# Start-up weight loading split in two stages, with the last step's softmax row sums and the PE order of the attention steps rearranged

A Trainium2 kernel in raw Bass, reviewed for correctness before it was run.

## The reference

~~~python
import numpy as np
import jax
import jax.numpy as jnp
def _softmax(x, axis=-1):
    return jax.nn.softmax(x, axis=axis)
def _gelu(x):
    return jax.nn.gelu(x, approximate=True)
def _silu(x):
    return jax.nn.silu(x)
def _sigmoid(x):
    return jax.nn.sigmoid(x)
def _layernorm(x, axis=-1, eps=1e-05):
    m = jnp.mean(x, axis=axis, keepdims=True)
    v = jnp.var(x, axis=axis, keepdims=True)
    return (x - m) / jnp.sqrt(v + eps)
def _scatter_add(tgt, idx, src, axis=0):
    return tgt.at[idx].add(src)
def _segment_sum(src, seg, n):
    return jax.ops.segment_sum(src, seg, n)
kernel_name = 'mk_adj_resnorm_d2_adj_r2_78f50d'
def setup_inputs(seed: int=0):
    np.random.seed(seed)
    _w = jnp.asarray
    def _rec_inputs():
        import jax
        import jax.numpy as jnp
        _gk = jax.random.key(seed)
        x = -0.0002928 + 1 * jax.random.normal(jax.random.fold_in(_gk, 1), (16, 512, 256), jnp.float32)
        _w = (1.0 + jnp.arange(512, dtype=jnp.float32)) ** (-0.5)
        _w = _w / _w.mean()
        _pij = jnp.clip(0.03125 * _w[:, None] * _w[None, :], 0.0, 1.0)
        _a = jax.random.uniform(jax.random.fold_in(_gk, 2), (16, 512, 512)) < _pij
        adj = _a.astype(jnp.int32)
        return (x, adj)
    x, adj = _rec_inputs()
    def _L0_gnn_setup():
        import jax, jax.numpy as jnp
        import numpy as np
        ALPHA = 0.2
        def _leaky(x):
            return jnp.where(x >= 0, x, ALPHA * x)
        key = jax.random.key(seed)
        k1, k2, k3, k4 = jax.random.split(key, 4)
        B, N, F_in, F_out = (4, 1024, 256, 256)
        h = jax.random.normal(k1, (B, N, F_in), dtype=jnp.float32)
        W = jax.random.normal(k2, (F_in, F_out), dtype=jnp.float32) * 0.05
        a = jax.random.normal(k3, (2 * F_out, 1), dtype=jnp.float32) * 0.05
        adj = jax.random.randint(k4, (B, N, N), 0, 2, dtype=jnp.int32)
        return {'h': h, 'W': W, 'a': a, 'adj': adj}
    _L0_gnn_all = _L0_gnn_setup()
    _L0_gnn_in = {k: v for k, v in _L0_gnn_all.items() if k in ('W', 'a')}
    del _L0_gnn_all
    def _L1_gnn_setup():
        import jax, jax.numpy as jnp
        import numpy as np
        B, N, H, NH = (8, 512, 256, 8)
        DK = H // NH
        key = jax.random.key(seed)
        ks = jax.random.split(key, 6)
        x = jax.random.normal(ks[0], (B, N, H), dtype=jnp.float32)
        adj = jax.random.randint(ks[1], (B, N, N), 0, 2, dtype=jnp.int32)
        adj = jnp.maximum(adj, jnp.eye(N, dtype=jnp.int32)[None])
        s = 1.0 / np.sqrt(H)
        Wq = jax.random.normal(ks[2], (H, H), dtype=jnp.float32) * s
        Wk = jax.random.normal(ks[3], (H, H), dtype=jnp.float32) * s
        Wv = jax.random.normal(ks[4], (H, H), dtype=jnp.float32) * s
        Wg = jax.random.normal(ks[5], (H, 2 * H), dtype=jnp.float32) * (1.0 / np.sqrt(2 * H))
        bg = jnp.zeros((H,), dtype=jnp.float32)
        return {'x': x, 'adj': adj, 'Wq': Wq, 'Wk': Wk, 'Wv': Wv, 'Wg': Wg, 'bg': bg}
    _L1_gnn_all = _L1_gnn_setup()
    _L1_gnn_in = {k: v for k, v in _L1_gnn_all.items() if k in ('Wq', 'Wk', 'Wv', 'Wg', 'bg')}
    del _L1_gnn_all
    return {'x': x, 'adj': adj, 'L0_gnn_W': _L0_gnn_in['W'], 'L0_gnn_a': _L0_gnn_in['a'], 'L1_gnn_Wq': _L1_gnn_in['Wq'], 'L1_gnn_Wk': _L1_gnn_in['Wk'], 'L1_gnn_Wv': _L1_gnn_in['Wv'], 'L1_gnn_Wg': _L1_gnn_in['Wg'], 'L1_gnn_bg': _L1_gnn_in['bg']}
def reference(x, adj, L0_gnn_W, L0_gnn_a, L1_gnn_Wq, L1_gnn_Wk, L1_gnn_Wv, L1_gnn_Wg, L1_gnn_bg):
    import jax
    import jax.numpy as jnp
    def _L0_gnn_ref(h, W, a, adj):
        import jax, jax.numpy as jnp
        import numpy as np
        ALPHA = 0.2
        def _leaky(x):
            return jnp.where(x >= 0, x, ALPHA * x)
        F_out = W.shape[1]
        Wh = jnp.matmul(h, W)
        Wh_sg = jax.lax.stop_gradient(Wh)
        a1 = a[:F_out, 0]
        a2 = a[F_out:, 0]
        s_i = Wh_sg @ a1
        s_j = Wh_sg @ a2
        e = _leaky(s_i[:, :, None] + s_j[:, None, :])
        e = jnp.where(adj > 0, e, jnp.float32(-9000000000000000.0))
        attention = jax.nn.softmax(e, axis=1)
        h_prime = jnp.einsum('bij,bjf->bif', attention, Wh)
        return _leaky(h_prime)
    def _L1_gnn_ref(x, adj, Wq, Wk, Wv, Wg, bg):
        import jax, jax.numpy as jnp
        import numpy as np
        B, N, H, NH = (8, 512, 256, 8)
        DK = H // NH
        b, n, h = x.shape
        q = (x @ Wq.T).reshape(b, n, NH, DK)
        k = (x @ Wk.T).reshape(b, n, NH, DK)
        v = (x @ Wv.T).reshape(b, n, NH, DK)
        scores = jnp.einsum('bqhd,bkhd->bhqk', q, k) / jnp.sqrt(jnp.float32(DK))
        mask = (adj != 0)[:, None, :, :]
        scores = jnp.where(mask, scores, -jnp.inf)
        attn = jax.nn.softmax(scores, axis=-1)
        c = jnp.einsum('bhqk,bkhd->bqhd', attn, v).reshape(b, n, h)
        gate = jax.nn.sigmoid(jnp.concatenate([c, x], axis=2) @ Wg.T + bg)
        return gate * x + (1.0 - gate) * c
    x = _layernorm(x + _L0_gnn_ref(x, L0_gnn_W, L0_gnn_a, adj), axis=-1)
    x = _layernorm(x + _L1_gnn_ref(x, adj, L1_gnn_Wq, L1_gnn_Wk, L1_gnn_Wv, L1_gnn_Wg, L1_gnn_bg), axis=-1)
    return x
_drawn_inputs = setup_inputs
def setup_inputs(seed=0):
    import zlib
    import numpy as np
    out = dict(_drawn_inputs(seed))
    spreads = {'L1_gnn_bg': (0.0, 0.49)}
    factors = {}
    for name, (base, spread) in spreads.items():
        noise = np.random.default_rng([zlib.crc32(name.encode()), seed]).standard_normal(out[name].shape)
        drawn = base * np.exp(spread * noise) if base else spread * noise
        out[name] = jnp.asarray(drawn.astype(out[name].dtype))
    for name, factor in factors.items():
        out[name] = (out[name] * factor).astype(out[name].dtype)
    return out
~~~

## The kernel before

This version passed the check below.

Parts that the change does not touch are left out, as marked.

~~~python
from contextlib import ExitStack
import concourse.bass as bass
from concourse import mybir
ALU = mybir.AluOpType
ACT = mybir.ActivationFunctionType
F32 = mybir.dt.float32
F32R = mybir.dt.float32r
BF16 = mybir.dt.bfloat16
I32 = mybir.dt.int32
P = 128
B, N, H, NH = 16, 512, 256, 8
DK = H // NH
NT = N // P
CT = H // P
GROUPS, GH = 2, 4
ALPHA = 0.2
EPS = 1e-5
SCALE = float(DK) ** -0.5
MASKED = -float(2 ** 53)
EMPTY = MASKED / 2
CONSTS = 2
S_TILES = GH * NT
ST_TILES = GH
# ... lines 24 to 39 left out
def gnn_kernel(nc, x, adj, w0, a_row, wqT, wkT, wvT, wgT, bg, out):
    with ExitStack() as ctx:
        def sb(name, shape, dt=F32):
            return ctx.enter_context(nc.sbuf_tensor(name, shape, dt))
        def psum(name, shape):
            return ctx.enter_context(nc.psum_tensor(name, shape, F32))
        def sem(name):
            return ctx.enter_context(nc.semaphore(name))
# ... lines 48 to 83 left out
        a2_row = sb("a2_row", [P, H])
        half_bg = sb("half_bg", [P, CT])
        ident = sb("ident", [P, P])
        ident_bf = sb("ident_bf", [P, P], BF16)
        ones32 = sb("ones32", [P, DK])
        minus_half = sb("minus_half", [P, NT])
        s_j = sb("s_j", [P, NT])
# ... lines 91 to 100 left out
        stats1 = sb("stats1", [P, NT, 6])
        mv1 = sb("mv1", [P, NT, 2])
        var1 = sb("var1", [P, NT])
        rstd1 = sb("rstd1", [P, NT])
        rstd1f = sb("rstd1f", [P, NT])
        shift1 = sb("shift1", [P, NT])
        row_max = sb("row_max", [P, GROUPS, S_TILES])
        neg_parts = sb("neg_parts", [P, GROUPS, 2 * S_TILES])
        max_rows = sb("max_rows", [2 * S_TILES, GROUPS, P])
        nonempty = sb("nonempty", [P, NT])
        inv_nonempty = sb("inv_nonempty", [P, NT])
        row_flag = sb("row_flag", [P, 2, NT])
        weights_loaded = sem("weights_loaded")
        consts_made = sem("consts_made")
        ident_steps = sem("ident_steps")
        weights_hi = sem("weights_hi")
        weights_ready = sem("weights_ready")
        adj_loaded = sem("adj_loaded")
        x_loaded = sem("x_loaded")
        adj_coded = sem("adj_coded")
        xT_ready = sem("xT_ready")
        x_hi_ready = sem("x_hi_ready")
        x_split = sem("x_split")
        s_i_ready = sem("s_i_ready")
        wh_ready = sem("wh_ready")
# ... lines 126 to 191 left out
        def in_register(eng, value):
            return value if isinstance(value, int) else eng.to_reg(value)
        def run(engine_step, eng):
            for t in range(4):
# ... lines 196 to 200 left out
                engine_step(Step(t))
        def split_product(pe, ps, parts, w_cols, x_cols):
            (w_hi, w_lo), (x_hi_, x_lo_) = parts
            last = None
            for ct in range(CT):
                for n, (w, xx) in enumerate(((w_hi, x_hi_), (w_lo, x_hi_), (w_hi, x_lo_))):
                    last = pe.matmul(ps, w_cols(w, ct), x_cols(xx, ct), start=(ct == 0 and n == 0),
                                     stop=(ct == CT - 1 and n == 2))
            return last
        block = ctx.enter_context(nc.Block())
        @block.sync
        def _(sp):
            sp.dma_start(work_a[:, 0, :], w0).then_inc(weights_loaded, 16)
            sp.dma_start(work_a[:, 1, :], wqT).then_inc(weights_loaded, 16)
            sp.dma_start(work_a[:, 2, :], wkT).then_inc(weights_loaded, 16)
            sp.dma_start(work_a[:, 3, :], wvT).then_inc(weights_loaded, 16)
            sp.dma_start(work_b[:, 0, :], wgT[1]).then_inc(weights_loaded, 16)
            sp.dma_start(wgc.rearrange("p c f -> p (c f)"), wgT[0]).then_inc(weights_loaded, 16)
            sp.dma_start(work_b[:, 1, 0:H], a_row[0:1, :].broadcast_to([P, H])).then_inc(weights_loaded, 16)
            sp.dma_start(a2_row[:], a_row[1:2, :].broadcast_to([P, H])).then_inc(weights_loaded, 16)
            sp.dma_start(half_bg[:], bg).then_inc(weights_loaded, 16)
            def number(batch):
                value = batch.count(1, 0)
                return value if isinstance(value, int) else sp.compute_val(value)
            def load_adj(n):
                sp.dma_start(adj_in[:], adj[bass.ds(n, 1)].rearrange("b (t p) k -> p (b t) k", p=P)
                             ).then_inc(adj_loaded, 16)
            def load_x(n):
                sp.dma_start(x_in[:], x[bass.ds(n, 1)].rearrange("b (t p) f -> p (b t) f", p=P)
                             ).then_inc(x_loaded, 16)
            def stack_heads(hh, work, stack, places):
                for part, row in places:
                    sp.dma_start(stack[row:row + 32, 2 * hh:2 * hh + 2, :].bitcast(F32),
                                 work[32 * hh:32 * hh + 32, part:part + 2, :]).then_inc(stacked[hh], 16)
            q_places, k_hi_places, k_lo_places = ((0, 0), (2, 32), (0, 64)), ((0, 0), (0, 32)), ((2, 64),)
            def place_max_rows(batch, g):
                copied = in_register(sp, batch.count(2, g + 1))
                used = in_register(sp, batch.back(1).count(32, 16 * (g + 1))) if batch.back(1) else None
                sp.wait_ge(consts_made, CONSTS)
                sp.wait_ge(max_rows_copied, copied)
                if batch.back(1):
                    sp.wait_ge(st_ready, used)
                for r in range(2):
                    dst = q_stack[96 + r:97 + r, GH * g:GH * g + GH, :].bitcast(F32)
                    sp.dma_start(dst.rearrange("r s (t q) -> r (s t) q", q=P),
                                 max_rows[S_TILES * r:S_TILES * r + S_TILES, g, :]
                                 ).then_inc(max_rows_loaded[g], 16)
            def step(st):
                f, b, c = st.f, st.b, st.c
                if b:
                    place_max_rows(b, 0)
                    place_max_rows(b, 1)
                if st.first:
                    load_adj(0)
                    load_x(0)
                    sp.wait_ge(adj_coded, 1)
                    load_adj(1)
                if st.after_next:
                    following = number(st.after_next)
                    coded = in_register(sp, st.next.count(1, 1))
                    sp.wait_ge(consts_made, CONSTS)
                    sp.wait_ge(adj_coded, coded)
                    load_adj(following)
                if st.next:
                    following = number(st.next)
                    added = in_register(sp, f.count(2, 2))
                    sp.wait_ge(consts_made, CONSTS)
                    sp.wait_ge(res0_added, added)
                    load_x(following)
                if f:
                    q_done, k_done = in_register(sp, f.count(2, 2)), in_register(sp, f.count(2, 2))
                    scored = in_register(sp, b.count(32, 16)) if b else None
                    sp.wait_ge(consts_made, CONSTS)
                    sp.wait_ge(q_split, q_done)
                    if b:
                        sp.wait_ge(st_ready, scored)
                    for hh in (0, 1):
                        stack_heads(hh, work_a, q_stack, q_places)
                    sp.wait_ge(consts_made, CONSTS)
                    sp.wait_ge(k_hi_ready, k_done)
                    stack_heads(0, work_b, k_stack, k_hi_places)
                    sp.wait_ge(consts_made, CONSTS)
                    sp.wait_ge(k_split, k_done)
# ... lines 284 to 304 left out
        def _(pe):
            def score_tiles(batch, g, first, count):
                for i in range(first, first + count):
                    s, qt, n = GH * g + i // NT, i % NT, S_TILES * g + i
# ... lines 309 to 312 left out
                    pe.matmul(s_ps[:, n % 2, :], q_stack[0:96, s, qt * P:(qt + 1) * P], k_stack[0:96, s, :],
                              start=True, stop=True).then_inc(s_ready, 1)
            def st_pair(batch, par, k):
                u = k // 2
                g, kt = u // NT, u % NT
                if k % (2 * NT) == 0:
                    pe.wait_ge(max_rows_loaded[g], batch.count(32, 32))
                for h4 in (2 * (k % 2), 2 * (k % 2) + 1):
                    s, n = GH * g + h4, GH * u + h4
                    if n >= 2 or batch.back(1):
                        pe.wait_ge(probs_ready, batch.count(32, n - 1))
                    pe.matmul(st_ps[:, n % 2, :], ident_bf[:], mask_k[:, par, kt, :], start=True, stop=False)
                    pe.matmul(st_ps[:, n % 2, :], k_stack[0:98, s, kt * P:(kt + 1) * P], q_stack[0:98, s, :],
                              start=False, stop=True).then_inc(st_ready, 1)
            def attend_values(batch, par, u):
                g, kt = u // NT, u % NT
                pe.wait_ge(probs_ready, batch.count(32, GH * (u + 1)))
                if kt == 0 and (g or batch.back(1)):
                    pe.wait_ge(av_copied, batch.count(2, g))
                for h4 in range(GH):
                    s = GH * g + h4
                    last = pe.matmul(av_ps[32 * h4:32 * h4 + 32, :], v[:, par, kt, DK * s:DK * s + DK],
                                     probs[:, kt, h4, :], start=(kt == 0), stop=(kt == NT - 1),
                                     skip_group_check=True)
                last.then_inc(av_done, 1)
            def row_sums(batch, g):
                pe.wait_ge(probs_added, batch.count(6, 3 * g + 3))
                for h4 in range(GH):
                    last = pe.matmul(misc_ps[32 * h4:32 * h4 + 32, :], ones32[:], probs[:, NT - 1, h4, :],
                                     start=True, stop=True, skip_group_check=True)
                last.then_inc(sums_ready, 1)
            def turn_maxima(batch, g):
                pe.wait_ge(neg_split, batch.count(2, g + 1))
                pe.transpose(misc_ps[0:2 * S_TILES, 0:P], neg_parts[:, g, :], ident[:]).then_inc(max_turned, 1)
            def turn_rows(j, src, done):
                for tt in range(NT):
                    last = pe.transpose(work_ps[:, j, tt * P:tt * P + P], src[:, tt, j * P:j * P + P], ident[:])
                last.then_inc(done, 1)
            def project_nodes(j, a_parts, w_parts, par, done, tiles=(0, 1)):
                pick = (lambda w, ct, tt: w[:, ct, tt * P:tt * P + P]) if par is None else \
                    (lambda w, ct, tt: w[:, par, ct, tt * P:tt * P + P])
                for a in tiles:
                    last = split_product(pe, work_ps[:, j, a * H:a * H + H], (a_parts, w_parts),
                                         lambda w, ct: pick(w, ct, 2 * j + a), lambda w, ct: w[:, ct, :])
                if 1 in tiles:
                    last.then_inc(done, 1)
            def project_features(j, w_parts, par, done):
                split_product(pe, work_ps[:, j, :], (w_parts, (x1_hi, x1_lo)),
                              lambda w, ct: w[:, ct, j * P:j * P + P], lambda a, ct: a[:, par, ct, :]
                              ).then_inc(done, 1)
            def turn_adj(j):
                bank = work_ps[:, j, :].bitcast(BF16)
# ... lines 365 to 370 left out
            def attend0(it):
                for jt in range(NT):
                    last = pe.matmul(work_ps[:, it // 2, (it % 2) * H:(it % 2) * H + H],
                                     work_a[:, jt, it * P:it * P + P], wh[:, jt, :], start=(jt == 0),
                                     stop=(jt == NT - 1))
                last.then_inc(att0_ready, 1)
            def gate_x(par, ft):
                cols = slice(ft * P, ft * P + P)
                for ct in range(CT):
                    for n, (w, xx) in enumerate(((wgx_hi, x1_hi), (wgx_lo, x1_hi), (wgx_hi, x1_lo))):
                        pe.matmul(work_ps[:, ft, :], w[:, ct, cols], xx[:, par, ct, :],
                                  start=(ct == 0 and n == 0), stop=False)
            def gate_c(par, ft):
                cols = slice(ft * P, ft * P + P)
                for ct in range(CT):
                    last = pe.matmul(work_ps[:, ft, :], wgc[:, ct, cols], cT[:, par, ct, :], start=False,
                                     stop=(ct == CT - 1))
                last.then_inc(gate_ready, 1)
            def turn_result(j):
                for a in range(2):
                    tt = 2 * j + a
                    for ct in range(CT):
                        last = pe.transpose(work_ps[:, j, a * H + ct * P:a * H + ct * P + P],
                                            diff[:, ct, tt * P:tt * P + P], ident[:])
                last.then_inc(y1_turned, 1)
            pe.wait_ge(consts_made, CONSTS)
            pe.wait_ge(weights_ready, 1)
            def step(st):
                f, b, c, par, alt = st.f, st.b, st.c, st.par, 1 - st.par
                if f:
                    pe.wait_ge(x_loaded, f.count(16, 16))
                    if f.back(1):
                        pe.wait_ge(v_copied, f.back(1).count(2, 2))
                    turn_rows(0, x_in, xT_ready)
                    turn_rows(1, x_in, xT_ready)
                if b:
                    score_tiles(b, 0, 8, 2)
                if c:
                    st_pair(c, par, 15)
                if b:
                    score_tiles(b, 0, 10, 2)
                if c:
                    attend_values(c, par, 6)
                if b:
                    score_tiles(b, 0, 12, 2)
                w0_product = (x_hi, x_lo), (w0_hi, w0_lo), None, wh_ready
                if f:
                    pe.wait_ge(x_split, f.count(2, 2))
# ... lines 419 to 425 left out
                if b:
                    if c:
                        pe.wait_ge(rec_ready, c.count(2, 1))
                    else:
                        pe.wait_ge(logits_masked, b.count(4, 4))
                    turn_maxima(b, 0)
                if c:
                    attend_values(c, par, 7)
                if f:
                    pe.wait_ge(adj_coded, f.count(1, 1))
                    for j in range(2):
                        pe.wait_ge(wh_copied, f.count(2, j + 1))
                        turn_adj(j)
                    if b:
                        pe.wait_ge(max_rows_copied, b.count(2, 1))
                    split_product(pe, misc_ps[:], ((wa1_hi, wa1_lo), (x_hi, x_lo)),
                                  lambda w, ct: w[:, ct, :], lambda a, ct: a[:, ct, :]).then_inc(s_i_ready, 1)
                if b:
                    st_pair(b, alt, 0)
                    score_tiles(b, 1, 0, 2)
                    st_pair(b, alt, 1)
                    st_pair(b, alt, 2)
                    st_pair(b, alt, 3)
                    attend_values(b, alt, 0)
                    st_pair(b, alt, 4)
                    attend_values(b, alt, 1)
                    score_tiles(b, 1, 2, 2)
                if c:
                    if f:
                        pe.wait_ge(logits_masked, f.count(4, 4))
                    elif b:
                        pe.wait_ge(max_rows_copied, b.count(2, 1))
                    else:
                        pe.wait_ge(rec_ready, c.count(2, 1))
                    row_sums(c, 1)
                if b:
                    score_tiles(b, 1, 4, 2)
                    st_pair(b, alt, 5)
                if f:
                    pe.wait_ge(probs0_ready, f.count(4, 4))
                    pe.wait_ge(wh_scaled, f.count(1, 1))
                    pe.wait_ge(masks_ready, f.count(2, 2))
                    attend0(0)
                if b:
                    score_tiles(b, 1, 6, 2)
                    st_pair(b, alt, 6)
                if f:
                    attend0(1)
                if b:
                    attend_values(b, alt, 2)
                    score_tiles(b, 1, 8, 2)
                if f:
# ... lines 478 to 483 left out
                if b:
                    score_tiles(b, 1, 12, 2)
                    attend_values(b, alt, 3)
                if c:
                    if f:
# ... lines 489 to 508 left out
                if f:
                    pe.wait_ge(x1_ready, f.count(1, 1))
                    for j in range(2):
                        if c:
                            pe.wait_ge(tanh_ready, c.count(2, j + 1))
                        else:
                            pe.wait_ge(att0_leaky, f.count(2, j + 1))
                        turn_rows(j, y, x1T_ready)
                if b:
                    st_pair(b, alt, 8)
                    st_pair(b, alt, 9)
                if f:
                    pe.wait_ge(x1_split, f.count(2, 2))
                    project_features(0, (wq_hi, wq_lo), par, q_ready)
                    project_features(1, (wq_hi, wq_lo), par, q_ready)
                if b:
                    pe.wait_ge(max_rows_copied, b.count(2, 2))
                    row_sums(b, 0)
                    attend_values(b, alt, 4)
                    st_pair(b, alt, 10)
                if f:
                    for j in range(2):
                        pe.wait_ge(q_split, f.count(2, j + 1))
                        project_features(j, (wk_hi, wk_lo), par, k_ready)
                if b:
                    st_pair(b, alt, 11)
                if c:
                    pe.wait_ge(y1T_ready, c.count(1, 1))
                    for j in range(2):
                        if f:
                            pe.wait_ge(k_split, f.count(2, j + 1))
                        else:
                            pe.wait_ge(tanh_ready, c.count(2, j + 1))
                        turn_result(j)
                if b:
                    attend_values(b, alt, 5)
                    st_pair(b, alt, 12)
                v_product = (x1_hi, x1_lo), (wv_hi, wv_lo), par, v_ready
                if f:
                    if c:
# ... lines 549 to 567 left out
        def _(act):
            def exp_pair(batch, k):
                u = k // 2
                g, kt = u // NT, u % NT
                if k % 2 == 0 and (g or batch.back(1)):
# ... lines 573 to 575 left out
                    else:
                        act.wait_ge(probs_added, batch.count(6, 3 * (g - 1) + kt + 1))
                for h4 in (2 * (k % 2), 2 * (k % 2) + 1):
                    n = GH * u + h4
# ... lines 580 to 587 left out
            def copy_max_rows(batch, g):
                act.wait_ge(max_turned, batch.count(2, g + 1))
                if batch.back(1):
                    act.wait_ge(max_rows_loaded[g], batch.back(1).count(32, 32))
                act.copy(max_rows[:, g, :], misc_ps[0:2 * S_TILES, 0:P]).then_inc(max_rows_copied, 1)
            def slope_att0(batch, j):
                act.wait_ge(att0_ready, batch.count(4, 2 * j + 2))
                act.mul(work_b[:, j, :], work_ps[:, j, :], ALPHA).then_inc(att0_sloped, 1)
            def tanh_gate(batch, ft):
                act.wait_ge(gate_ready, batch.count(2, ft + 1))
                act.activation(mix[:, ft, :], work_ps[:, ft, :], ACT.Tanh, bias=half_bg[:, ft:ft + 1], scale=0.5
                               ).then_inc(tanh_ready, 1)
            def step(st):
                f, b, c, par, alt = st.f, st.b, st.c, st.par, 1 - st.par
                if f:
# ... lines 603 to 655 left out
                if f:
                    for j in range(2):
                        act.wait_ge(q_ready, f.count(2, j + 1))
                        act.copy(work_a[:, j, :].bitcast(F32R), work_ps[:, j, :]).then_inc(q_hi_ready, 1)
                if b:
                    exp_pair(b, 10)
                if f:
                    for j in range(2):
                        act.wait_ge(k_ready, f.count(2, j + 1))
                        act.copy(work_b[:, j, :].bitcast(F32R), work_ps[:, j, :]).then_inc(k_hi_ready, 1)
                if b:
                    exp_pair(b, 11)
# ... lines 668 to 680 left out
                    act.wait_ge(v_ready, f.count(2, 2))
                    act.copy(v[:, par, 2:4, :], work_ps[:, 1, :].rearrange("p (a f) -> p a f", a=2)
                             ).then_inc(v_copied, 1)
                if b:
                    exp_pair(b, 14)
                if c:
                    act.wait_ge(shift1_ready, c.count(1, 1))
                    for tt in range(NT):
                        last = act.activation(res[:, tt, :], res[:, tt, :], ACT.Identity, bias=shift1[:, tt:tt + 1],
                                              scale=rstd1f[:, tt:tt + 1])
                    last.then_inc(out_ready, 1)
            act.wait_ge(consts_made, CONSTS)
            act.wait_ge(weights_ready, 1)
            run(step, act)
        @block.vector
        def _(dve):
            def max_tiles(batch, par, g, first, count):
                if first == 0 and batch.back(1):
                    dve.wait_ge(neg_split, batch.back(1).count(2, g + 1))
                for i in range(first, first + count):
                    qt, n = i % NT, S_TILES * g + i
                    scored = in_register(dve, batch.count(32, n + 1))
                    dve.wait_ge(consts_made, CONSTS)
                    dve.wait_ge(s_ready, scored)
                    dve.tensor_tensor_reduce(s_ps[:, n % 2, :], s_ps[:, n % 2, :], mask_q[:, par, qt, :], 1.0,
                                             2 * MASKED, ALU.add, ALU.max, row_max[:, g, i:i + 1]
                                             ).then_inc(s_maxed, 1)
            def split_maxima(batch, g):
                dve.wait_ge(s_maxed, batch.count(32, 16 * (g + 1)))
                if batch.back(1):
                    dve.wait_ge(max_turned, batch.back(1).count(2, g + 1))
                hi, lo = neg_parts[:, g, 0:S_TILES], neg_parts[:, g, S_TILES:2 * S_TILES]
                dve.tensor_scalar(hi.bitcast(F32R), row_max[:, g, :], -1.0, None, ALU.mult
                                  ).then_inc(neg_hi_ready, 1)
                dve.wait_ge(neg_hi_ready, batch.count(2, g + 1))
                dve.scalar_tensor_tensor(out=lo.bitcast(F32R), in0=row_max[:, g, :], scalar=-1.0, in1=hi,
                                         op0=ALU.mult, op1=ALU.subtract).then_inc(neg_split, 1)
            def flag_rows(batch, par):
                dve.tensor_scalar(nonempty[:], row_max[:, 0, 0:NT], EMPTY, None, ALU.is_gt
# ... lines 720 to 725 left out
                dve.tensor_tensor(row_flag[:, par, :], nonempty[:], inv_nonempty[:], ALU.mult
                                  ).then_inc(row_flag_ready, 1)
            def lo_part(j, dst, hi, done):
                dve.tensor_tensor(dst, work_ps[:, j, :], hi, ALU.subtract).then_inc(done, 1)
            def normalise_group(batch, par, g):
                if g or batch.back(1):
                    dve.wait_ge(c_ready, batch.count(2, g))
                dve.wait_ge(sums_ready, batch.count(2, g + 1))
                dve.reciprocal(rec[:], misc_ps[:]).then_inc(rec_ready, 1)
                dve.wait_ge(rec_ready, batch.count(2, g + 1))
                dve.wait_ge(av_copied, batch.count(2, g + 1))
                dve.tensor_tensor(cT[:, par, g, :], cT[:, par, g, :], rec[:], ALU.mult).then_inc(c_ready, 1)
            def node_stats(batch, j):
                dve.wait_ge(res0_added, batch.count(2, j + 1))
                for tt in (2 * j, 2 * j + 1):
                    last = dve.bn_stats(stats0[:, tt, :], y[:, tt, :])
                last.then_inc(stats0_ready, 1)
            def code_adj(batch):
                dve.wait_ge(adj_loaded, batch.count(16, 16))
                dve.tensor_copy(adj_code[:], adj_in[:])
            def mask_adj(par):
                dve.tensor_scalar(mask_q[:, par], adj_in[:], 0.0, MASKED, ALU.is_equal, ALU.mult
                                  ).then_inc(adj_coded, 1)
            def step(st):
                f, b, c, par, alt = st.f, st.b, st.c, st.par, 1 - st.par
                if st.first:
                    code_adj(f)
                    mask_adj(par)
                if b:
                    max_tiles(b, alt, 0, 8, 2)
                if f:
                    for j in range(2):
                        dve.wait_ge(x_hi_ready, f.count(2, j + 1))
                        lo_part(j, x_lo[:, j, :], x_hi[:, j, :], x_split)
                if b:
                    max_tiles(b, alt, 0, 10, 6)
                    split_maxima(b, 0)
                    flag_rows(b, alt)
                if f:
                    copied = in_register(dve, f.count(2, 2))
                    dve.wait_ge(consts_made, CONSTS)
                    dve.wait_ge(wh_copied, copied)
                    for tt in range(NT):
                        last = dve.tensor_tensor_reduce(y[:, tt, :], wh[:, tt, :], a2_row[:], 1.0, 0.0, ALU.mult,
                                                        ALU.add, s_j[:, tt:tt + 1])
                    last.then_inc(s_j_ready, 1)
                    if c:
                        dve.wait_ge(st_ready, c.count(32, 32))
                    for j in range(2):
                        dve.wait_ge(adjT_ready, f.count(2, j + 1))
                        src = work_ps[:, j, :].bitcast(BF16).rearrange("p (a i) -> p a i", a=2)
                        dve.tensor_scalar(mask_0[:, 2 * j:2 * j + 2, :], src, 0.0, MASKED, ALU.is_le, ALU.mult)
                        dve.tensor_scalar(mask_k[:, par, 2 * j:2 * j + 2, :], src, 0.0, MASKED, ALU.is_equal,
                                          ALU.mult).then_inc(masks_ready, 1)
                    if b:
                        for hh in range(4):
                            moved = in_register(dve, b.count(96, 96))
                            dve.wait_ge(consts_made, CONSTS)
                            dve.wait_ge(stacked[hh], moved)
# ... lines 785 to 788 left out
                    for jt in range(NT):
                        dve.tensor_tensor_reduce(work_a[:, jt, :], misc_ps[:], mask_0[:, jt, :], 1.0, 4 * MASKED,
                                                 ALU.add, ALU.max, max_i[:, jt:jt + 1]
                                                 ).then_inc(logits_masked, 1)
# ... lines 793 to 820 left out
                for j in range(2):
                    if f:
                        dve.wait_ge(att0_sloped, f.count(2, j + 1))
                        dve.tensor_tensor(y[:, 2 * j:2 * j + 2, :].rearrange("p a f -> p (a f)"), work_ps[:, j, :],
                                          work_b[:, j, :], ALU.max).then_inc(att0_leaky, 1)
                    if b:
                        max_tiles(b, alt, 1, 8 + 4 * j, 4 - 2 * j)
# ... lines 828 to 889 left out
                    dve.wait_ge(rstd1_ready, c.count(1, 1))
                    dve.wait_ge(row_flag_ready, c.count(1, 1))
                    dve.tensor_tensor(rstd1f[:], rstd1[:], row_flag[:, par, :], ALU.mult).then_inc(rstd1f_ready, 1)
                    dve.wait_ge(rstd1f_ready, c.count(1, 1))
                    dve.scalar_tensor_tensor(out=shift1[:], in0=mv1[:, :, 0], scalar=-1.0, in1=rstd1f[:],
                                             op0=ALU.mult, op1=ALU.mult).then_inc(shift1_ready, 1)
                if f:
                    max_tiles(f, par, 0, 2, 6)
            dve.memset(ones32[:], 1.0)
            dve.memset(minus_half[:], -0.5)
            dve.memset(wa1_lo[:].bitcast(F32), 1.0)
            dve.memset(k_stack[96:98].bitcast(F32), 1.0).then_inc(consts_made, 1)
            dve.wait_ge(weights_loaded, 9 * 16)
            staged = [(work_a[:, 0, :], w0_hi, w0_lo), (work_a[:, 1, :], wq_hi, wq_lo),
                      (work_a[:, 2, :], wk_hi, wk_lo), (work_a[:, 3, :], wv_hi, wv_lo),
                      (work_b[:, 0, :], wgx_hi, wgx_lo)]
            flat = "p c f -> p (c f)"
            for src, hi, _lo in staged:
                dve.tensor_copy(hi.rearrange(flat), src).then_inc(weights_hi, 1)
            dve.wait_ge(weights_hi, 5)
            for src, hi, lo in staged:
                dve.tensor_tensor(lo.rearrange(flat), src, hi.rearrange(flat), ALU.subtract)
            dve.tensor_scalar(half_bg[:], half_bg[:], 0.5, None, ALU.mult)
            for ct in range(CT):
                dve.tensor_tensor_reduce(y[:, ct, :], work_a[:, 0, ct * H:ct * H + H], work_b[:, 1, 0:H], 1.0, 0.0,
                                         ALU.mult, ALU.add, wa1[:, ct:ct + 1]).then_inc(weights_hi, 1)
            dve.wait_ge(weights_hi, 7)
            dve.wait_ge(consts_made, CONSTS)
            for ct in range(CT):
                dve.tensor_scalar(wa1_hi[:, ct, :], ident[:], 0.0, wa1[:, ct:ct + 1], ALU.mult, ALU.add
                                  ).then_inc(weights_hi, 1)
            dve.wait_ge(weights_hi, 9)
            for ct in range(CT):
                last = dve.tensor_scalar(wa1_lo[:, ct, :], wa1_hi[:, ct, :], -1.0, wa1[:, ct:ct + 1], ALU.mult,
                                         ALU.add)
            last.then_inc(weights_ready, 1)
            run(step, dve)
        @block.gpsimd
        def _(pool):
            pool.memset(ident[:], 0.0).then_inc(ident_steps, 1)
            pool.wait_ge(ident_steps, 1)
            pool.affine_select(out=ident[:], in_=ident[:], compare_op=ALU.not_equal, fill=1.0, base=0,
                               pattern=[[-1, P]], channel_multiplier=1).then_inc(ident_steps, 1)
            pool.wait_ge(ident_steps, 2)
            pool.tensor_copy(ident_bf[:], ident[:]).then_inc(consts_made, 1)
            def add_probs(batch, u):
                g, kt = u // NT, u % NT
                pool.wait_ge(av_done, batch.count(8, u + 1))
                if kt > 1:
                    pool.wait_ge(probs_added, batch.count(6, 3 * g + kt - 1))
                pool.tensor_tensor(probs[:, kt], probs[:, kt], probs[:, kt - 1], ALU.add).then_inc(probs_added, 1)
            def add_residual(batch, j):
                tiles = slice(2 * j, 2 * j + 2)
                pool.wait_ge(att0_leaky, batch.count(2, j + 1))
                pool.tensor_tensor(y[:, tiles, :], y[:, tiles, :], x_in[:, tiles, :], ALU.add
                                   ).then_inc(res0_added, 1)
            def step(st):
                f, b, c, par = st.f, st.b, st.c, st.par
                if c:
                    add_probs(c, 6)
                    add_probs(c, 7)
                if f:
                    for jt in range(NT):
                        masked = in_register(pool, f.count(4, jt + 1))
                        pool.wait_ge(consts_made, CONSTS)
                        pool.wait_ge(logits_masked, masked)
                        pool.tensor_scalar(work_b[:, jt, :], work_a[:, jt, :], s_j[:, jt:jt + 1], ALPHA, ALU.add,
                                           ALU.mult).then_inc(logits_sloped, 1)
                if c:
                    if c.back(1):
                        pool.wait_ge(out_stored, c.back(1).count(16, 16))
                    pool.tensor_tensor(x1T[:], x1_hi[:, par], x1_lo[:, par], ALU.add).then_inc(x1T_rebuilt, 1)
                if f:
# ... lines 963 to 969 left out
                if b:
                    add_probs(b, 1)
                if c:
                    pool.wait_ge(x1T_rebuilt, c.count(1, 1))
                    pool.wait_ge(c_ready, c.count(2, 2))
                    pool.tensor_tensor(diff[:], x1T[:], cT[:, par], ALU.subtract).then_inc(diff_ready, 1)
                if f:
                    add_residual(f, 0)
# ... lines 978 to 1003 left out
def kernel(x, adj, L0_gnn_W, L0_gnn_a, L1_gnn_Wq, L1_gnn_Wk, L1_gnn_Wv, L1_gnn_Wg, L1_gnn_bg):
# ... lines 1005 to 1023 left out
    args = [nc.dram_tensor(f"in_{k}", a.shape, _mybir.dt.from_np(a.dtype), kind="ExternalInput").ap()
            for k, a in ins.items()]
    args.append(nc.dram_tensor("out_x", (B, N, H), F32, kind="ExternalOutput").ap())
# ... lines 1027 to 1030 left out
~~~

## The change

The kernel should start its first batch sooner. Only `w0`, the attention vector and the bias are loaded and prepared up front, under `w0_loaded` and `w0_ready`; the four other weight splits move into the first step, behind the first `x` and `adj` loads. In the final step, where GpSimd would be on the critical path, the PE sums the remaining probability tiles itself by accumulating three `ones32` products per head instead of waiting for two more Pool additions. `attend_values(b, alt, 0)` moves one score pair earlier, to a point where its inputs are already known to be ready.

~~~diff
--- before.py
+++ after.py
@@ -109,8 +109,10 @@
         max_rows = sb("max_rows", [2 * S_TILES, GROUPS, P])
         nonempty = sb("nonempty", [P, NT])
         inv_nonempty = sb("inv_nonempty", [P, NT])
         row_flag = sb("row_flag", [P, 2, NT])
+        w0_loaded = sem("w0_loaded")
+        w0_ready = sem("w0_ready")
         weights_loaded = sem("weights_loaded")
         consts_made = sem("consts_made")
         ident_steps = sem("ident_steps")
         weights_hi = sem("weights_hi")
@@ -209,17 +211,18 @@
             return last
         block = ctx.enter_context(nc.Block())
         @block.sync
         def _(sp):
-            sp.dma_start(work_a[:, 0, :], w0).then_inc(weights_loaded, 16)
-            sp.dma_start(work_a[:, 1, :], wqT).then_inc(weights_loaded, 16)
-            sp.dma_start(work_a[:, 2, :], wkT).then_inc(weights_loaded, 16)
-            sp.dma_start(work_a[:, 3, :], wvT).then_inc(weights_loaded, 16)
-            sp.dma_start(work_b[:, 0, :], wgT[1]).then_inc(weights_loaded, 16)
-            sp.dma_start(wgc.rearrange("p c f -> p (c f)"), wgT[0]).then_inc(weights_loaded, 16)
-            sp.dma_start(work_b[:, 1, 0:H], a_row[0:1, :].broadcast_to([P, H])).then_inc(weights_loaded, 16)
-            sp.dma_start(a2_row[:], a_row[1:2, :].broadcast_to([P, H])).then_inc(weights_loaded, 16)
-            sp.dma_start(half_bg[:], bg).then_inc(weights_loaded, 16)
+            sp.dma_start(work_a[:, 0, :], w0).then_inc(w0_loaded, 16)
+            sp.dma_start(work_b[:, 1, 0:H], a_row[0:1, :].broadcast_to([P, H])).then_inc(w0_loaded, 16)
+            sp.dma_start(a2_row[:], a_row[1:2, :].broadcast_to([P, H])).then_inc(w0_loaded, 16)
+            sp.dma_start(half_bg[:], bg).then_inc(w0_loaded, 16)
+            def load_weights():
+                sp.dma_start(work_a[:, 1, :], wqT).then_inc(weights_loaded, 16)
+                sp.dma_start(work_a[:, 2, :], wkT).then_inc(weights_loaded, 16)
+                sp.dma_start(work_a[:, 3, :], wvT).then_inc(weights_loaded, 16)
+                sp.dma_start(work_b[:, 0, :], wgT[1]).then_inc(weights_loaded, 16)
+                sp.dma_start(wgc.rearrange("p c f -> p (c f)"), wgT[0]).then_inc(weights_loaded, 16)
             def number(batch):
                 value = batch.count(1, 0)
                 return value if isinstance(value, int) else sp.compute_val(value)
             def load_adj(n):
@@ -250,10 +253,11 @@
                 if b:
                     place_max_rows(b, 0)
                     place_max_rows(b, 1)
                 if st.first:
+                    load_x(0)
                     load_adj(0)
-                    load_x(0)
+                    load_weights()
                     sp.wait_ge(adj_coded, 1)
                     load_adj(1)
                 if st.after_next:
                     following = number(st.after_next)
@@ -334,13 +338,14 @@
                     last = pe.matmul(av_ps[32 * h4:32 * h4 + 32, :], v[:, par, kt, DK * s:DK * s + DK],
                                      probs[:, kt, h4, :], start=(kt == 0), stop=(kt == NT - 1),
                                      skip_group_check=True)
                 last.then_inc(av_done, 1)
-            def row_sums(batch, g):
-                pe.wait_ge(probs_added, batch.count(6, 3 * g + 3))
-                for h4 in range(GH):
-                    last = pe.matmul(misc_ps[32 * h4:32 * h4 + 32, :], ones32[:], probs[:, NT - 1, h4, :],
-                                     start=True, stop=True, skip_group_check=True)
+            def row_sums(batch, g, first=NT - 1):
+                pe.wait_ge(probs_added, batch.count(6, 3 * g + first))
+                for kt in range(first, NT):
+                    for h4 in range(GH):
+                        last = pe.matmul(misc_ps[32 * h4:32 * h4 + 32, :], ones32[:], probs[:, kt, h4, :],
+                                         start=(kt == first), stop=(kt == NT - 1), skip_group_check=True)
                 last.then_inc(sums_ready, 1)
             def turn_maxima(batch, g):
                 pe.wait_ge(neg_split, batch.count(2, g + 1))
                 pe.transpose(misc_ps[0:2 * S_TILES, 0:P], neg_parts[:, g, :], ident[:]).then_inc(max_turned, 1)
@@ -393,9 +398,9 @@
                         last = pe.transpose(work_ps[:, j, a * H + ct * P:a * H + ct * P + P],
                                             diff[:, ct, tt * P:tt * P + P], ident[:])
                 last.then_inc(y1_turned, 1)
             pe.wait_ge(consts_made, CONSTS)
-            pe.wait_ge(weights_ready, 1)
+            pe.wait_ge(w0_ready, 1)
             def step(st):
                 f, b, c, par, alt = st.f, st.b, st.c, st.par, 1 - st.par
                 if f:
                     pe.wait_ge(x_loaded, f.count(16, 16))
@@ -444,10 +449,10 @@
                     st_pair(b, alt, 0)
                     score_tiles(b, 1, 0, 2)
                     st_pair(b, alt, 1)
                     st_pair(b, alt, 2)
+                    attend_values(b, alt, 0)
                     st_pair(b, alt, 3)
-                    attend_values(b, alt, 0)
                     st_pair(b, alt, 4)
                     attend_values(b, alt, 1)
                     score_tiles(b, 1, 2, 2)
                 if c:
@@ -456,9 +461,9 @@
                     elif b:
                         pe.wait_ge(max_rows_copied, b.count(2, 1))
                     else:
                         pe.wait_ge(rec_ready, c.count(2, 1))
-                    row_sums(c, 1)
+                    row_sums(c, 1, first=NT - 1 if b else 1)
                 if b:
                     score_tiles(b, 1, 4, 2)
                     st_pair(b, alt, 5)
                 if f:
@@ -517,8 +522,10 @@
                 if b:
                     st_pair(b, alt, 8)
                     st_pair(b, alt, 9)
                 if f:
+                    if st.first:
+                        pe.wait_ge(weights_ready, 1)
                     pe.wait_ge(x1_split, f.count(2, 2))
                     project_features(0, (wq_hi, wq_lo), par, q_ready)
                     project_features(1, (wq_hi, wq_lo), par, q_ready)
                 if b:
@@ -689,9 +696,9 @@
                         last = act.activation(res[:, tt, :], res[:, tt, :], ACT.Identity, bias=shift1[:, tt:tt + 1],
                                               scale=rstd1f[:, tt:tt + 1])
                     last.then_inc(out_ready, 1)
             act.wait_ge(consts_made, CONSTS)
-            act.wait_ge(weights_ready, 1)
+            act.wait_ge(w0_ready, 1)
             run(step, act)
         @block.vector
         def _(dve):
             def max_tiles(batch, par, g, first, count):
@@ -745,8 +752,16 @@
                 dve.tensor_copy(adj_code[:], adj_in[:])
             def mask_adj(par):
                 dve.tensor_scalar(mask_q[:, par], adj_in[:], 0.0, MASKED, ALU.is_equal, ALU.mult
                                   ).then_inc(adj_coded, 1)
+            flat = "p c f -> p (c f)"
+            def split_weights(pairs, done):
+                for src, hi, _lo in pairs:
+                    dve.tensor_copy(hi.rearrange(flat), src).then_inc(weights_hi, 1)
+                dve.wait_ge(weights_hi, done)
+                for src, hi, lo in pairs:
+                    last = dve.tensor_tensor(lo.rearrange(flat), src, hi.rearrange(flat), ALU.subtract)
+                return last
             def step(st):
                 f, b, c, par, alt = st.f, st.b, st.c, st.par, 1 - st.par
                 if st.first:
                     code_adj(f)
@@ -768,8 +783,13 @@
                     for tt in range(NT):
                         last = dve.tensor_tensor_reduce(y[:, tt, :], wh[:, tt, :], a2_row[:], 1.0, 0.0, ALU.mult,
                                                         ALU.add, s_j[:, tt:tt + 1])
                     last.then_inc(s_j_ready, 1)
+                    if st.first:
+                        dve.wait_ge(weights_loaded, 5 * 16)
+                        split_weights([(work_a[:, 1, :], wq_hi, wq_lo), (work_a[:, 2, :], wk_hi, wk_lo),
+                                       (work_a[:, 3, :], wv_hi, wv_lo), (work_b[:, 0, :], wgx_hi, wgx_lo)], 9
+                                      ).then_inc(weights_ready, 1)
                     if c:
                         dve.wait_ge(st_ready, c.count(32, 32))
                     for j in range(2):
                         dve.wait_ge(adjT_ready, f.count(2, j + 1))
@@ -898,32 +918,24 @@
             dve.memset(ones32[:], 1.0)
             dve.memset(minus_half[:], -0.5)
             dve.memset(wa1_lo[:].bitcast(F32), 1.0)
             dve.memset(k_stack[96:98].bitcast(F32), 1.0).then_inc(consts_made, 1)
-            dve.wait_ge(weights_loaded, 9 * 16)
-            staged = [(work_a[:, 0, :], w0_hi, w0_lo), (work_a[:, 1, :], wq_hi, wq_lo),
-                      (work_a[:, 2, :], wk_hi, wk_lo), (work_a[:, 3, :], wv_hi, wv_lo),
-                      (work_b[:, 0, :], wgx_hi, wgx_lo)]
-            flat = "p c f -> p (c f)"
-            for src, hi, _lo in staged:
-                dve.tensor_copy(hi.rearrange(flat), src).then_inc(weights_hi, 1)
-            dve.wait_ge(weights_hi, 5)
-            for src, hi, lo in staged:
-                dve.tensor_tensor(lo.rearrange(flat), src, hi.rearrange(flat), ALU.subtract)
+            dve.wait_ge(w0_loaded, 4 * 16)
+            split_weights([(work_a[:, 0, :], w0_hi, w0_lo)], 1)
             dve.tensor_scalar(half_bg[:], half_bg[:], 0.5, None, ALU.mult)
             for ct in range(CT):
                 dve.tensor_tensor_reduce(y[:, ct, :], work_a[:, 0, ct * H:ct * H + H], work_b[:, 1, 0:H], 1.0, 0.0,
                                          ALU.mult, ALU.add, wa1[:, ct:ct + 1]).then_inc(weights_hi, 1)
-            dve.wait_ge(weights_hi, 7)
+            dve.wait_ge(weights_hi, 3)
             dve.wait_ge(consts_made, CONSTS)
             for ct in range(CT):
                 dve.tensor_scalar(wa1_hi[:, ct, :], ident[:], 0.0, wa1[:, ct:ct + 1], ALU.mult, ALU.add
                                   ).then_inc(weights_hi, 1)
-            dve.wait_ge(weights_hi, 9)
+            dve.wait_ge(weights_hi, 5)
             for ct in range(CT):
                 last = dve.tensor_scalar(wa1_lo[:, ct, :], wa1_hi[:, ct, :], -1.0, wa1[:, ct:ct + 1], ALU.mult,
                                          ALU.add)
-            last.then_inc(weights_ready, 1)
+            last.then_inc(w0_ready, 1)
             run(step, dve)
         @block.gpsimd
         def _(pool):
             pool.memset(ident[:], 0.0).then_inc(ident_steps, 1)
@@ -945,10 +957,11 @@
                                    ).then_inc(res0_added, 1)
             def step(st):
                 f, b, c, par = st.f, st.b, st.c, st.par
                 if c:
-                    add_probs(c, 6)
-                    add_probs(c, 7)
+                    if b:
+                        add_probs(c, 6)
+                        add_probs(c, 7)
                 if f:
                     for jt in range(NT):
                         masked = in_register(pool, f.count(4, jt + 1))
                         pool.wait_ge(consts_made, CONSTS)
~~~

## The check

The check is the build for the chip, then a run in the instruction-level simulator with its race detector on. The run must end, and the outputs must be finite and agree with the reference within bounds. The ways it can end:

A. it passes
B. a data race: two accesses to the same memory (SBUF, PSUM or DRAM) that nothing orders, a PSUM bank conflict among them
C. a semaphore race: a wait that different increments can meet, or an increment or clear that is not ordered with a wait and can change what the wait sees
D. deadlock or hang: instructions wait on each other for ever, whether the build finds the cycle, the simulator stops, or the run times out
E. NaN or inf turns up in an output or on the way
F. wrong values: finite, but they differ from the reference by more than the check allows
G. a read of memory that was never written or still holds another tile's data, or an access out of bounds
H. the build refuses the kernel: no space, an operand or instruction that the hardware rules do not allow, or a check of the builder such as low-precision accumulation
I. the chip stops the program with an error

## The review, before the run

**Staging buffers `work_a[:, 1..3]` and `work_b[:, 0]` (highest risk).** They now hold raw weights while step 0 is already running.
- The DMAs are issued in `load_weights()` with no wait before them. DVE waits `weights_loaded, 5 * 16`, and five DMAs of 16 give 80.
- The next writer of `work_a` is the DVE logits reduction, later in DVE order.
- That reduction reads `mask_0`, which DVE has just written, so it needs a wait on `masks_ready`. The wait would sit in the elided lines just before it. `masks_ready` is raised after the split, so the same wait also orders the split's reads before the logits' writes.
- Pool writes `work_b[:, jt]` only after `logits_masked`, which DVE raises after the split.
- ACT's `slope_att0` write to `work_b[:, 0]` follows `att0_ready`. PE reaches that only after `masks_ready`.
- ACT's q copies into `work_a` follow `q_ready`, which follows `weights_ready`.

**Semaphore counts.**
- `w0_loaded`: four DMAs, wait 64.
- `weights_hi`: 1 (w0), then +2 (`wa1`) = 3, then +2 (`wa1_hi`) = 5, then +4 in step 0 = 9. The waits are 1, 3, 5 and 9, and all increments come from DVE.
- `weights_ready`: one increment, on the last `lo` subtraction. Earlier DVE writes finish before it.

**Weight consumers.**
- `w0_*`, `wa1_*`, `a2_row` and `half_bg` are complete before `w0_ready`, which PE and ACT wait for.
- `wq`, `wk` and `wv` are used on PE after `if st.first: pe.wait_ge(weights_ready, 1)`.
- `wgx` and `wgc` are first needed by a `c` batch, two steps later. `wgc` is covered through DVE's wait on all five DMAs.

**Start-up deadlock.** The split waits only on DMAs and on earlier DVE work. PE's `weights_ready` wait comes after `attend0`, which already needs `masks_ready`, raised after the split. No cycle is found.

**Last-step row sums.** Only step `c` without `b` uses `first=1`, and Pool skips units 6 and 7 under the same condition.
- For batch 15 the wait is 15·6 + 3 + 1 = 94. Total Pool increments are 16·6 − 2 = 94, so the wait is met.
- The fourth addition of the batch (u=5) makes `probs[:, 1]` = p0 + p1. PE then sums tiles 1, 2 and 3, which is the full sum with nothing counted twice.
- Tiles 2 and 3 come from ACT. PE has already waited `probs_ready` 32 in `attend_values(c, par, 7)`.
- No later batch needs the two missing increments.

**PSUM accumulation.** The four head groups are open together in the `misc_ps` bank, each in its own 32-partition quadrant. The Trainium skill's page "PSUM — Partial Sum Buffer" makes the clearing of written-bits per bank and quadrant, so the interleaved `start=(kt == first)` products do not clear each other. `attend_values` already uses this shape. The preceding `rec_ready` wait protects the earlier contents of `misc_ps`.

**Pool order without the two additions.** The `x1T` rebuild reads `x1_hi` and `x1_lo` of batch 15. Pool is already ordered after those writes through `av_done` in the step before. The write to `x1T` is guarded by `out_stored`.

**Earlier `attend_values(b, alt, 0)` (least trust).**
- It needs `probs_ready` 4. `st_pair(b, alt, 2)` has n=5 and already waits n − 1 = 4, so this adds no wait.
- It also needs `av_copied` for the previous batch's second group. If ACT copied that bank only after `exp_pair(b, 3)`, PE and ACT would block each other, because `st_pair` 3 now follows the attend.
- The ACT order there is elided. PE issues the previous batch's last attend before any `st_pair` of `b`, so a copy before `exp_pair` 3 is the natural place.

**Numerics and rules.** Shapes, dtypes and operands match the old calls. Summing three tiles in PSUM instead of on Pool changes only rounding. Two extra semaphores are small against the 256 on the core, of which some are reserved.

Chances: A 86, B 4, C 1, D 5, E 1, F 1, G 1, H 1, I 0.

Forecast: A.

## The result

The version passed the check.

## Which parts matter

Each of these was run through the same check:

- the change without its part at lines 772 to 916 (from `if c:`) of the kernel before: deadlocked ("DeadlockException: Deadlock detected! / simulate(): machine quiescent with 18 timeline(s) still parked — deadlock: /   core 0 I-4006: parked on SemWait { wait: SyncWait { sync_type: semaphore, id: 101, ant_name: Some("w0_ready"), wait_mode: sem_ge_imm, wait_value: Some(1), wait_reg: None }, receive_overhead_ns: 4 }")

## Why

**Start-up counts.** The old single wait covered nine DMAs. It is now two waits on two semaphores.
- `w0_loaded` gets four DMAs of 16, and DVE waits `4 * 16`.
- `weights_loaded` gets five, and DVE waits `5 * 16`.
- `weights_hi` rises 1, 3, 5 at start-up and 9 in the first step. The waits are 1, 3, 5 and 9.

The run with lines 772 to 916 left out shows what a mismatch costs. That part ends at the old `dve.wait_ge(weights_hi, 7)`, so the later `last.then_inc(w0_ready, 1)` stays. DVE therefore stands at `dve.wait_ge(weights_loaded, 9 * 16)`, which needs 144 while SP can supply only 80. That wait comes before the `w0_ready` increment in DVE's code. PE and ACT wait for `w0_ready` before their first step, so they wait for DVE, and DVE waits for a count nobody can supply. The tool's message shows one of the 18 parked timelines, on `w0_ready`, without naming its engine. That DVE is held at 144 is counted from the code.

**Raw weights in reused buffers.** `work_a[:, 1..3]` and `work_b[:, 0]` hold unsplit weights while the first step is already running.
- DVE splits them before its own write `dve.tensor_tensor_reduce(work_a[:, jt, :], ...)`.
- Pool's write to `work_b` waits for `logits_masked`, which that instruction raises.
- ACT's `slope_att0` waits for `att0_ready`. PE raises it after waiting for `masks_ready`, and DVE raises that after the split.

Placing the split after the logits would make it read logits in place of weights (not run).

**First use of the split weights.** PE waits `weights_ready` before `project_features`. Before that, PE passes `attend0`, which waits for `masks_ready`, and DVE signals that only after the split. The new wait therefore states directly an order that is already largely implied. Whether it could be dropped was not run. The split stands behind DVE's waits on `x_hi_ready` and `wh_copied`, so it does depend on earlier PE work. PE has itself passed `x_split` and `wh_copied` before its `weights_ready` wait, so the new wait closes no cycle.

**Row sums in the last step.** Pool skips units 6 and 7 exactly when `b` is absent, and PE takes `first=1` under the same test.
- PE's wait is 15·6 + 3 + 1 = 94, and Pool's total is 96 − 2 = 94.
- At that count `probs[:, 1]` holds tiles 0 and 1, and PE adds tiles 2 and 3.
- Those two tiles are ordered by `probs_ready` in `attend_values(c, par, 7)`.

Keeping the old wait would ask for 96 and hang. Skipping the additions while keeping `first=NT - 1` leaves the wait at 96 and would hang too; with the wait alone lowered, PE would sum one tile of four. None of these was run.

**PSUM.** The three products per head interleave across four heads in one bank. Each head writes its own 32 partitions from `32 * h4`, so a `start` clears only its own quadrant. Two groups open in one quadrant could not both use `start` safely (not run). `rec_ready` at group 0 protects the previous contents of `misc_ps`.

**Moved attend.** `st_pair(b, alt, 2)` already waits for `probs_ready` 4, because its second tile has n=5. `attend_values(b, alt, 0)` needs the same 4, so that wait adds nothing. Its `av_copied` wait depends on elided lines; the pass shows no hang there.

**Not settled.** No run isolates the row-sum change, the moved attend or the placement of the split within the step. Nothing shown measures the speed gain.

## On a chip

The Trainium skill's page "DMA: Bandwidth & Descriptors" supports the shared load semaphores, since each wait asks for the full total of all DMAs on it. The page "PSUM — Partial Sum Buffer" reports that accumulation groups in different quadrants of one bank are independent on trn2, which the new row sums rely on. No chip run is shown, so real timing and the intended earlier start remain open.

## The review in hindsight

The forecast was right. The deciding work was counting both sides of each split semaphore ("Pool increments are 16·6 − 2 = 94, so the wait is met", and 1, 3, 5, 9 for `weights_hi`), together with tracing the next writers of `work_a` and `work_b` past the new split.

The run with a part left out fits the `weights_loaded` count: 80 supplied against 144 asked is a hang, though the message itself names `w0_ready`.

The `av_copied` doubt about the moved attend could only be closed by inference, because ACT's order is elided. The review said so, and the pass settles it as far as a hang goes.

One small gap is that the swap of `load_x(0)` and `load_adj(0)` got no line. It is harmless, since each has its own semaphore and neither waits on the other. The start-up line also did not trace that the earlier DVE work in the step waits on `x_hi_ready` and `wh_copied`; its finding of no cycle still holds.

## What to carry to other kernels

When one load semaphore is split into stages, recount increments against every wait on both halves. A wait that keeps the old total parks its engine, in this kernel before it can raise the semaphore the others need. When raw data stays longer in a scratch buffer, find the next writer of that buffer on every engine and the wait that places it after the last read. When one engine drops work for a particular step, check that the engine taking it over uses the same condition and a wait no larger than the reduced total, yet large enough to cover the work it still reads.
